# A change to a kernel

A Trainium2 kernel in raw Bass. Each change is traced through the code before it is run; then its result is given, and at the end why.

## The inputs

From the reference program:

~~~python
kernel_name = 'mk_adaln_d1_jaxref_r8_2aa181'
~~~

The reference program's inputs, by name, type and shape:

~~~text
L0_attn_x: float32 [8, 256, 512]
L0_attn_codes_attn: int32 [4, 512, 512]
L0_attn_scales_attn: float32 [4, 512, 8]
L0_attn_codes_gu: int32 [2, 1792, 512]
L0_attn_scales_gu: float32 [2, 1792, 8]
L0_attn_codes_down: int32 [512, 1792]
L0_attn_scales_down: float32 [512, 28]
L0_attn_lora_A_h: float32 [6, 16, 512]
L0_attn_lora_A_down: float32 [16, 1792]
L0_attn_lora_B_attn: float32 [4, 512, 16]
L0_attn_lora_B_gu: float32 [2, 1792, 16]
L0_attn_lora_B_down: float32 [512, 16]
L0_ffn_W_gate: float16 [1792, 512]
L0_ffn_W_up: float16 [1792, 512]
L0_ffn_W_down: float16 [512, 1792]
L0_c: float32 [8, 512]
L0_wmod: float32 [512, 3072]
~~~

## The kernel

This version passes the check below. Parts that the changes do not touch are left out, as marked.

~~~python
import concourse.bass as bass
from concourse import mybir
from contextlib import ExitStack
P = 128
NB, SEQ, H, I, R = 8, 256, 512, 1792, 16
T = NB * SEQ
KT = H // P
MT = I // P
TG, GT = 4, 512
TT = T // P
BLOCK = 64
UNIT = 12 * P
HALF = MT // 2
EPS = 1e-5
SHIFT = [-0.035814154893159866, -3.722414255142212, -0.4697154462337494, -3.2984719276428223,
         -1.0957497358322144, -2.6926143169403076, -1.9447404146194458]
OFFSET = [0.011445658281445503, 0.013174708932638168, 0.15736202895641327, 0.17014329135417938,
          0.338535875082016, 0.3751530349254608, 0.3761288821697235]
LEAD = 0.0039697647687094795
NF = len(SHIFT)
WS = 256.0
MS = 64.0
HS = 1.0 / 16.0
def adaln_kernel(nc, x, codes_attn, scales_attn, codes_gu, scales_gu, codes_down, scales_down,
                 lora_A_h, lora_A_down, lora_B_attn, lora_B_gu, lora_B_down,
                 W_gate, W_up, W_down, cond, wmod, gates_dram, out):
    f32, f16, i32 = mybir.dt.float32, mybir.dt.float16, mybir.dt.int32
# ... lines 28 to 32 left out
    with ctx:
        def sb(name, nbytes):
            return ctx.enter_context(nc.sbuf_tensor(name, [P, nbytes // 4], f32))
        def view(region, at, dt, n):
            size = 2 if dt == f16 else 4
            v = region[:, at // 4:(at + n * size) // 4]
            return v if dt == f32 else v.bitcast(dt)
        def sem(name):
            return ctx.enter_context(nc.semaphore(name))
        HID = sb("hidden_region", HALF * 2 * T * 2)
        X1 = sb("x1_region", TT * 2 * KT * P * 2)
        Z = sb("z_region", TT * H * 4)
        WD = sb("down_weights_region", MT * 2 * H * 2)
        DQ = sb("dequant_region", 5 * UNIT * 4)
        NAT = sb("natural_region", 2 * UNIT * 2)
# ... lines 48 to 63 stand in the diff
        z = view(Z, 0, f32, TT * H).rearrange("p (t n) -> p t n", t=TT)
        hid = view(HID, 0, f16, HALF * 2 * T).rearrange("p (m a n) -> p m a n", m=HALF, a=2)
        hid2 = view(HID, 0, f16, MT * 2 * GT).rearrange("p (m a n) -> p m a n", m=MT, a=2)
        WdT = view(WD, 0, f16, MT * 2 * H).rearrange("p (m a n) -> p m a n", m=MT, a=2)
# ... lines 68 to 70 left out
        acc = view(DQ, 3 * UNIT * 4, f32, 2 * UNIT).rearrange("p (s n) -> p s n", s=2)
        nat = view(NAT, 0, f16, 2 * UNIT).rearrange("p (a n) -> p a n", a=2)
        srow = view(SR, 0, f32, 2 * GT).rearrange("p (s n) -> p s n", s=2)
        A_gu = view(LSH, 0, f16, 2 * H)
        B_dn = view(LSH, 2 * H * 2, f16, H)
        codesZ = view(Z, 0, i32, 2 * UNIT).rearrange("p (s n) -> p s n", s=2)
        codesW = view(WD, 0, i32, 2 * UNIT).rearrange("p (s n) -> p s n", s=2)
        xin = view(Z, 2 * UNIT * 4, f32, 4 * 2 * H).rearrange("p (s j n) -> p s j n", s=4, j=2)
        hmod1 = view(Z, 2 * UNIT * 4 + 4 * 4096, f32, 2 * H).rearrange("p (k n) -> p k n", k=KT)
        WoT = view(HID, 32768, f16, 2 * 4 * H).rearrange("p (a o n) -> p a o n", a=2, o=4)
        M1T = view(HID, 40960, f16, 4 * 2 * H).rearrange("p (k a n) -> p k a n", k=4, a=2)
        qkvS = view(HID, 49152, f16, 2 * 2 * H).rearrange("p (s a n) -> p s a n", s=2, a=2)
        raw_sa = view(HID, 53248, f32, 128).rearrange("p (m t s) -> p m t s", m=4, t=4)
        raw_sg = view(HID, 53760, f32, 224).rearrange("p (g m s) -> p g m s", g=2, m=MT)
        raw_sd = view(HID, 54656, f32, 112).rearrange("p (t m s) -> p t m s", t=4, m=MT)
        sc_o = view(HID, 55104, f32, 32)
        sc_q = view(HID, 55232, f32, 96).rearrange("p (t m s) -> p t m s", t=4, m=3)
        rawA = view(HID, 0, f32, 6 * H + I)
        rawB = view(HID, 19456, f32, 48 * R).rearrange("p (t r) -> p t r", t=48)
        Bst = view(HID, 22528, f16, 48 * 96).rearrange("p (t c) -> p t c", t=48)
        A_at = view(WTR, 0, f16, 4 * H)
        B_at = view(WTR, 4096, f16, 4 * H)
        wm = view(X1, 0, f32, 2 * 4 * H).rearrange("p (s k n) -> p s k n", s=2, k=4)
        rows = view(X1, 16384, f32, 6 * H).rearrange("p (j n) -> p j n", j=6)
# ... lines 95 to 101 stand in the diff
        hmod2 = view(SR, 4096, f32, 2 * H).rearrange("p (k n) -> p k n", k=KT)
        ffn_nat = view(NAT, 0, f16, 2 * UNIT).rearrange("p (s n) -> p s n", s=2)
        F_gu = view(DQ, 0, f16, MT * 2 * H).rearrange("p (m g n) -> p m g n", m=MT, g=2)
        F_d = view(WD, 0, f16, MT * H).rearrange("p (m n) -> p m n", m=MT)
        orow = view(WTR, 0, f32, 2 * H).rearrange("p (s n) -> p s n", s=2)
        gateB = view(WTR, 4096, f32, 2 * H).rearrange("p (s n) -> p s n", s=2)
        bank = [ctx.enter_context(nc.psum_tensor(f"bank{i}", [P, 512], f32)) for i in range(8)]
        gate_bank, up_bank, prep_bank, out_bank = bank[0:2], bank[2:4], bank[4:6], bank[4:6]
        d_bank, ln_bank, fold_bank = bank[0:2], bank[6:8], bank[0:4]
        ffn_gu_bank = bank[2][:, :].bitcast(f16)
        ffn_d_bank = bank[3][:, 0:256].bitcast(f16)
        stack_clear, ident_ready, lora_b_in, lora_a_in, scales_in, cond_in = map(
# ... lines 114 to 129 stand in the diff
        g_done, u_done, silu_done, hid_mul, hid_hi, hid_lo = map(
            sem, ["g_done", "u_done", "silu_done", "hid_mul", "hid_hi", "hid_lo"])
        d_done, z_evac, y_step, x2_done, xg_in = map(
            sem, ["d_done", "z_evac", "y_step", "x2_done", "xg_in"])
        ffn_in = [sem("ffn_in0"), sem("ffn_in1")]
        ffn_T, ffn_gu_out, ffn_d_out = map(sem, ["ffn_T", "ffn_gu_out", "ffn_d_out"])
        gateb_in, o_done, o_mul, out_ready = map(sem, ["gateb_in", "o_done", "o_mul", "out_ready"])
        out_dma = [sem("out_dma0"), sem("out_dma1")]
        def wait(eng, s, value):
            if isinstance(value, int) and value <= 0:
# ... lines 140 to 145 stand in the diff
            def load_x(b):
                if b >= 4:
                    sp.wait_ge(ln_T, b - 3)
# ... lines 149 to 156 stand in the diff
                    src = codes_attn[3, 0:3 * P].rearrange("(t p) n -> p t n", p=P)
                elif q == 1:
                    src = codes_attn[3, 3 * P:4 * P].rearrange("(t p) n -> p t n", p=P)
                else:
                    src = codes_attn[0:3, (q - 2) * P:(q - 1) * P].rearrange("m p n -> p m n")
                n = 1 if q == 1 else 3
                sp.dma_start(codesZ[:, q % 2, 0:n * H].rearrange("p (t n) -> p t n", t=n), src)\
                    .then_inc(codes_in[q % 2], 16)
            def load_mlp(m, p, codes, first):
# ... lines 166 to 169 left out
                sp.dma_start(codes[:, p, 0:2 * H].rearrange("p (g n) -> p g n", g=2),
                             codes_gu[:, bass.ds(m * P, P)].rearrange("g p n -> p g n"))\
                    .then_inc(codes_in[p], 16)
                sp.dma_start(codes[:, p, 2 * H:3 * H].rearrange("p (t n) -> p t n", t=4),
                             codes_down[:, bass.ds(m * P, P)].rearrange("(t p) n -> p t n", p=P))\
                    .then_inc(codes_in[p], 16)
            def load_wmod(n, j):
                if n >= 2:
                    sp.wait_ge(mod_done, n - 1)
                sp.dma_start(wm[:, n % 2], wmod[:, j * H:(j + 1) * H].rearrange("(k p) n -> p k n", p=P))\
# ... lines 180 to 195 stand in the diff
                         scales_down.rearrange("(t p) s -> p t s", p=P)).then_inc(scales_mlp_in, 16)
            load_x(2)
            load_x(3)
            load_attn(4)
            sp.wait_ge(clamp_step, 8)
            sp.dma_start(gates_dram[0], rows[0:NB, 2]).then_inc(gates_out, 16)
            sp.dma_start(gates_dram[1], rows[0:NB, 5]).then_inc(gates_out, 16)
# ... lines 203 to 233 left out
            def store(tg):
                for j in range(4):
                    sp.wait_ge(out_ready, 4 * tg + j + 1)
                    sp.dma_start(out_rows[bass.ds(tg * GT + j * P, P)], orow[:, j % 2]).then_inc(out_dma[j % 2], 16)
            sp.wait_ge(x2_done, TT)
# ... lines 239 to 241 left out
                load_gate(tg + 1)
            store(3)
            sp.wait_ge(out_dma[0], 16 * TT // 2)
            sp.wait_ge(out_dma[1], 16 * TT // 2)
# ... lines 246 to 251 stand in the diff
                               pattern=[[-1, P]], channel_multiplier=1).then_inc(ident_ready, 1)
            def low_a(dst, src):
                pool.tensor_tensor(dst, src, dst, ALU.subtract).then_inc(a_ready, 1)
            def ln_power(c, n):
                pool.wait_ge(ln_var, c + 1)
                pool.tensor_tensor(rstd[:, 0:n], varpe[:, 0:n], minus_half[:, 0:n], ALU.pow).then_inc(ln_rstd, 1)
            def ln_low(L, b, dst, hmod):
                pool.wait_ge(ln_hi, L + 1)
                view4 = dst[:, bass.ds(2 * b, 2)].rearrange("p j a k n -> p a k j n")
                pool.tensor_tensor(view4[:, 1], hmod.rearrange("p k (j n) -> p k j n", j=2), view4[:, 0],
                                   ALU.subtract).then_inc(ln_lo, 1)
            def natural_low(q, p, n):
                pool.wait_ge(nat_hi, q + 1)
                t = n // 3 if n == UNIT else 0
                for c in range(3):
# ... lines 267 to 272 stand in the diff
            def mlp_tile(m, p, slot, finish):
                for tg in range(TG):
                    hidden_low(4 * m + tg, tg % 2, hid[:, slot, :, tg * GT:(tg + 1) * GT])
# ... lines 276 to 302 stand in the diff
            ln_low(6, 6, hT, hmod1)
            ln_low(7, 7, hT, hmod1)
            natural_low(Q0, 0, UNIT)
            with pool.Fori(0, 3) as i:
                mlp_tile(2 * i, 0, 2 * i, True)
                mlp_tile(2 * i + 1, 1, 2 * i + 1, True)
            mlp_tile(6, 0, 6, True)
# ... lines 310 to 320 left out
            with pool.Fori(0, TG) as tg:
                with pool.Fori(0, MT // 2) as i:
                    for s in range(2):
# ... lines 324 to 352 stand in the diff
                     else [0, 3, 4, 5, 6, 7][q])
                act.activation(nat[:, 0, 0:n], acc[:, p, 0:n], ACT.Copy).then_inc(nat_hi, 1)
            def stack(g, bk, n, dst):
                act.wait_ge(lora_T, g + 1)
                act.activation(dst, bk[0:96, 0:n * 64].bitcast(f16).rearrange("p (t n) -> p t n", t=n),
                               ACT.Copy).then_inc(lora_out, 1)
            def prep_high(j, bk, dst, src=None):
                act.wait_ge(prep_done, j + 1)
                act.activation(dst, bk[:, :] if src is None else src(bk), ACT.Copy).then_inc(prep_hi, 1)
# ... lines 362 to 373 left out
            def silu(n, s):
                act.wait_ge(g_done, n + 1)
                wait(act, hid_lo, n - 1)
                return act.activation(srow[:, s], gate_bank[s][:, :], ACT.Silu,
                                      scale=1.0 / WS)
            def hidden_high(n, s, dst):
                act.wait_ge(hid_mul, n + 1)
                act.activation(dst[:, 0], srow[:, s], ACT.Copy).then_inc(hid_hi, 1)
            act.wait_ge(codes_in[0], 16)
            for i in range(NF):
                square(0, 0, i, codesZ, UNIT)
                if i == 1:
# ... lines 386 to 423 stand in the diff
                    stack(3, bank[7], 6, loraM[0:96, 8:14, 0:128])
                if ot == 2:
                    stack(4, bank[6], 8, loraM[0:96, 0:8, 128:256])
                    stack(5, bank[7], 6, loraM[0:96, 8:14, 128:256])
                if ot == 3:
                    stack(6, bank[6], 4, B_dn[0:96].rearrange("p (t n) -> p t n", t=4))
# ... lines 430 to 437 stand in the diff
            def x1_high(tg, k):
                act.wait_ge(x1_done, 4 * tg + k + 1)
                act.activation(x1T[:, 4 * tg:4 * tg + 4, 0, k], bank[k % 2][:, :].rearrange("p (t n) -> p t n", t=4),
# ... lines 441 to 448 stand in the diff
            square(Q0, 0, 2, codesZ, UNIT)
            x1_high(0, 3)
            ln_modulate(4, 4, 0, hT, hmod1)
            x1_high(1, 0)
            square(Q0, 0, 3, codesZ, UNIT)
            x1_high(1, 1)
            ln_modulate(5, 5, 0, hT, hmod1)
            x1_high(1, 2)
# ... lines 457 to 462 stand in the diff
            ln_modulate(7, 7, 0, hT, hmod1)
            x1_high(2, 2)
            square(Q0, 0, 6, codesZ, UNIT)
# ... lines 466 to 473 stand in the diff
            prep_high(J0, prep_bank[0], WT[:, 0, 0, 0])
            square(Q1, 1, 2, codesZ, UNIT)
            x1_high(3, 3)
# ... lines 477 to 508 left out
            mlp_tile(0, 0, 0, True, True, codesZ)
            mlp_tile(1, 1, 1, True, True, codesZ)
            with act.Fori(1, 3) as i:
# ... lines 512 to 519 stand in the diff
                    act.activation(z[:, 2 * b + j], d_bank[j][:, :], ACT.Copy, scale=1.0 / (WS * HS))\
                        .then_inc(z_evac, 1)
            mlp_tile(7, 1, 0, True, True, codesW)
# ... lines 523 to 558 left out
        def _(dve):
            dve.memset(Bst[:, :, :], 0.0).then_inc(stack_clear, 1)
            K = LEAD * WS
            dve.wait_ge(scales_in, 16)
            dve.tensor_scalar(sc_o.rearrange("p (t s) -> p t s", t=4), raw_sa[:, 3], K, None, ALU.mult)
            dve.tensor_scalar(sc_q.rearrange("p t m s -> p m t s"), raw_sa[:, 0:3], K, None, ALU.mult)\
                .then_inc(scales_ready, 1)
            def linear(q, p, codes, scale, n):
                wait(dve, nat_lo, 3 * (q - 1))
                dve.scalar_tensor_tensor(acc[:, p, 0:n].rearrange("p (s c) -> p s c", c=BLOCK),
# ... lines 569 to 577 stand in the diff
                                         ALU.add, ALU.mult).then_inc(sq_used, 1)
            def prep_low(j, bk, dst, hi, src=None):
                dve.wait_ge(prep_hi, j + 1)
                dve.tensor_tensor(dst, bk[:, :] if src is None else src(bk), hi, ALU.subtract).then_inc(prep_evac, 1)
            def ln_statistics(c, tiles):
                n = len(tiles)
                for t in range(n):
                    last = dve.bn_stats(stats[:, t], tiles[t])
                last.then_inc(ln_stat, 1)
                dve.wait_ge(ln_stat, 2 * c + 1)
                for t in range(n):
                    last = dve.bn_aggr(moments[:, t], stats[:, t])
# ... lines 590 to 592 left out
            def ln_normalise(c, L, tiles, dst):
                dve.wait_ge(ln_rstd, c + 1)
                for t in range(len(tiles)):
                    last = dve.tensor_scalar(dst[t], tiles[t], moments[:, t, 0:1], rstd[:, t:t + 1],
                                             ALU.subtract, ALU.mult)
                    if t % 2:
                        last.then_inc(ln_xn, 1)
                dve.wait_ge(ln_xn, L + len(tiles) // 2)
            def x_tiles(c):
                return [xin[:, (2 * c + t // 2) % 4, t % 2] for t in range(4)]
            def ln_first(c):
                for b in (2 * c, 2 * c + 1):
                    dve.wait_ge(x_in[b % 4], 16 * (b // 4 + 1))
# ... lines 606 to 616 stand in the diff
                dve.scalar_tensor_tensor(clamp[0:NB, 1], g, -1.0, g, ALU.mult, ALU.max).then_inc(clamp_step, 1)
                dve.wait_ge(clamp_step, 4 * c + 2)
                dve.tensor_scalar(clamp[0:NB, 1], clamp[0:NB, 1], 0.25, None, ALU.max).then_inc(clamp_step, 1)
                dve.wait_ge(clamp_step, 4 * c + 3)
                dve.scalar_tensor_tensor(g, clamp[0:NB, 0], -1.0, clamp[0:NB, 1], ALU.add, ALU.mult)\
                    .then_inc(clamp_step, 1)
# ... lines 623 to 629 stand in the diff
            dve.tensor_copy(csT.rearrange("p k b -> p (k b)"), bank[7][:, 0:4 * NB]).then_inc(cs_ready, 1)
            product(0, 0, 1, UNIT)
            dve.wait_ge(lora_a_in, 16 * 7)
            dve.tensor_copy(A_at[0:96], rawA[0:96, 0:4 * H]).then_inc(a_hi, 1)
            dve.tensor_copy(A_gu[0:96], rawA[0:96, 4 * H:6 * H]).then_inc(a_hi, 1)
            dve.tensor_copy(loraM[0:96, :, 256:384], rawA[0:96, 6 * H:].rearrange("p (m n) -> p m n", m=MT))\
                .then_inc(a_hi, 1)
# ... lines 637 to 720 stand in the diff
            for k in range(KT):
# ... lines 722 to 729 stand in the diff
            prep_low(J0, prep_bank[0], WT[:, 0, 0, 1], WT[:, 0, 0, 0])
            product(Q1, 1, 1, UNIT)
            x1_low(3, 3)
# ... lines 733 to 818 left out
                    output(tg, j)
            group(0)
            with dve.Fori(1, TG) as tg:
# ... lines 822 to 828 stand in the diff
            last.then_inc(cs_T, 1)
            def lora_transpose(g, bk, t0, n):
# ... lines 831 to 840 stand in the diff
            def three_passes(dst, lhs, rhs, first, end):
                pe.matmul(dst, lhs[0], rhs[0], start=first, stop=False)
                pe.matmul(dst, lhs[0], rhs[1], start=False, stop=False)
                return pe.matmul(dst, lhs[1], rhs[0], start=False, stop=end)
            def prep(j, bk, blocks):
                wait(pe, prep_evac, j - 1)
                for c, (cols, rowf, colf) in enumerate(blocks):
                    dst = bk[:, c * P:(c + 1) * P]
                    pe.matmul(dst, nat[:, 0, cols], ident, start=True, stop=False)
                    pe.matmul(dst, nat[:, 1, cols], ident, start=False, stop=False)
                    last = pe.matmul(dst, rowf, colf, start=False, stop=True)
                last.then_inc(prep_done, 1)
            def prep_wo(q, t, ot):
                prep(ot, prep_bank[ot % 2],
                     [(slice(t * H + o * P, t * H + (o + 1) * P), A_at[0:96, 3 * H + o * P:3 * H + (o + 1) * P],
                       B_at[0:96, 3 * H + ot * P:3 * H + (ot + 1) * P]) for o in range(4)])
            def prep_qkv(ot):
                bk = prep_bank[ot % 2]
                pe.wait_ge(nat_lo, 3 * (3 + ot))
                pe.wait_ge(prep_evac, 3 + ot)
                for m in range(3):
                    pe.matmul(bk[:, :], ident, nat[:, 0, m * H:(m + 1) * H], start=(m == 0), stop=False)
                    pe.matmul(bk[:, :], ident, nat[:, 1, m * H:(m + 1) * H], start=False, stop=False)
                    last = pe.matmul(bk[:, :], B_at[0:96, m * H + ot * P:m * H + (ot + 1) * P],
                                     A_at[0:96, m * H:(m + 1) * H], start=False, stop=(m == 2))
                last.then_inc(prep_done, 1)
            def fold(ot):
# ... lines 868 to 877 stand in the diff
                for k in range(KT):
                    for j in range(2):
                        at = (k % 2) * SEQ + j * P
                        last = pe.transpose(ln_bank[k // 2][:, at:at + P], src[:, j, k * P:(k + 1) * P], identF)
                last.then_inc(ln_T, 1)
            pe.wait_ge(bst_ready, 1)
            pe.wait_ge(bst_hi, 2)
# ... lines 885 to 914 stand in the diff
                    lora_transpose(3, bank[7], 24, 6)
                elif ot == 2:
                    pe.wait_ge(lora_out, 4)
                    lora_transpose(4, bank[6], 30, 8)
                    lora_transpose(5, bank[7], 38, 6)
                else:
                    pe.wait_ge(lora_out, 6)
# ... lines 922 to 929 stand in the diff
            ln_transpose(3, xin[:, 3])
            def prep_mlp(m, p, t):
                j = J0 + 3 * m + t
                pe.wait_ge(nat_lo, 3 * (Q0 + m) + t + 1)
                lm = loraM[:, m]
                if t < 2:
                    blocks = [(slice(t * H + k * P, t * H + (k + 1) * P),
                               A_gu[0:96, t * H + k * P:t * H + (k + 1) * P], lm[0:96, t * P:(t + 1) * P])
                              for k in range(KT)]
                else:
                    blocks = [(slice(2 * H + o * P, 2 * H + (o + 1) * P), lm[0:96, 256:384],
# ... lines 941 to 1090 left out
~~~

## The check

Each version is built for the chip and then run in the instruction-level simulator with its race detector on. The run must end, and the outputs must be finite and agree with the reference within bounds. A version can fail by a data race, a semaphore race, a deadlock, NaN or inf, wrong values, a read of memory that it has not written, or a refusal by the build. The simulator fills memory that was never written with NaN and refuses most reads of bytes that still belong to an earlier tile.

## Change 1, to the kernel above

~~~diff
--- before.py
+++ after.py
@@ -48,16 +48,17 @@
         WTR = sb("weights_region", 2 * 2 * 2 * H * 2)
         SR = sb("scratch_region", 8192)
         LSH = sb("lora_shared_region", (2 * H + H) * 2)
-        CST = sb("constants_region", 512 + 256 + 256 + 512 + 1344 + 192)
+        CST = sb("constants_region", 512 + 3 * 256 + 512 + 1344 + 224)
         identF = view(CST, 0, f32, P)
         ident = view(CST, 512, f16, P)
         identS = view(CST, 768, f16, P)
-        modT = view(CST, 1024, f32, NB * 16).rearrange("p (b c) -> p b c", b=NB)
-        sc_gu = view(CST, 1536, f32, MT * 24).rearrange("p (m s) -> p m s", m=MT)
-        small = view(CST, 2880, f32, 48)
+        identK = view(CST, 1024, f16, P)
+        modT = view(CST, 1280, f32, NB * 16).rearrange("p (b c) -> p b c", b=NB)
+        sc_gu = view(CST, 1792, f32, MT * 24).rearrange("p (m s) -> p m s", m=MT)
+        small = view(CST, 3136, f32, 56)
         stats = small[:, 0:24].rearrange("p (t s) -> p t s", t=4)
         moments = small[:, 24:32].rearrange("p (t s) -> p t s", t=4)
-        varpe, rstd, minus_half = small[:, 32:36], small[:, 36:40], small[:, 40:44]
+        varpe, rstd, minus_half, offset0 = small[:, 32:36], small[:, 36:40], small[:, 40:44], small[:, 44:45]
         def acts(region):
             return view(region, 0, f16, TT * 2 * KT * P).rearrange("p (t a k n) -> p t a k n", t=TT, a=2, k=KT)
         hT, x1T, h2T = acts(HID), acts(X1), acts(X1)
@@ -95,7 +96,6 @@
         clamp = view(X1, 28672, f32, 2 * H).rearrange("p (s n) -> p s n", s=2)
         crow = view(SR, 4096, f32, H)
         csT = view(SR, 6144, f32, 4 * NB).rearrange("p (k b) -> p k b", k=4)
-        mrow = srow
         xr = view(WTR, 0, f32, 2 * H).rearrange("p (j n) -> p j n", j=2)
         gateA = view(WTR, 4096, f32, H)
         xn2 = view(SR, 0, f32, 2 * H).rearrange("p (j n) -> p j n", j=2)
@@ -114,16 +114,16 @@
             sem, ["stack_clear", "ident_ready", "lora_b_in", "lora_a_in", "scales_in", "cond_in"])
         bst_hi, bst_ready, lora_T, lora_out, a_hi, a_ready, scales_ready, scales_mlp_in = map(
             sem, ["bst_hi", "bst_ready", "lora_T", "lora_out", "a_hi", "a_ready", "scales_ready", "scales_mlp_in"])
-        silu_c, cs_T, cs_ready, mod_done, row_done, modT_T, modT_ready, clamp_step, gates_out = map(
-            sem, ["silu_c", "cs_T", "cs_ready", "mod_done", "row_done", "modT_T", "modT_ready",
+        silu_c, cs_T, cs_ready, mod_done, row_done, modT_ready, clamp_step, gates_out = map(
+            sem, ["silu_c", "cs_T", "cs_ready", "mod_done", "row_done", "modT_ready",
                   "clamp_step", "gates_out"])
         wmod_in = [sem("wmod_in0"), sem("wmod_in1")]
         codes_in = [sem("codes_in0"), sem("codes_in1")]
         x_in = [sem(f"x_in{s}") for s in range(4)]
-        sq_ready, lin_done, sq_used, chain, nat_hi, nat_lo = map(
-            sem, ["sq_ready", "lin_done", "sq_used", "chain", "nat_hi", "nat_lo"])
+        sq_ready, lead_sq, lead_sum, lead_done, lin_done, sq_used, nat_hi, nat_lo = map(
+            sem, ["sq_ready", "lead_sq", "lead_sum", "lead_done", "lin_done", "sq_used", "nat_hi", "nat_lo"])
         prep_done, prep_hi, prep_evac = map(sem, ["prep_done", "prep_hi", "prep_evac"])
-        fold_done, m_step, m_hi, m_lo = map(sem, ["fold_done", "m_step", "m_hi", "m_lo"])
+        fold_done, m_hi, m_lo = map(sem, ["fold_done", "m_hi", "m_lo"])
         ln_stat, ln_var, ln_rstd, ln_xn, ln_T, ln_mod, ln_hi, ln_lo = map(
             sem, ["ln_stat", "ln_var", "ln_rstd", "ln_xn", "ln_T", "ln_mod", "ln_hi", "ln_lo"])
         x1_done, x1_hi, x1_lo = map(sem, ["x1_done", "x1_hi", "x1_lo"])
@@ -140,6 +140,12 @@
                 return
             eng.wait_ge(s, value)
         Q0, J0 = 6, 8
+        LEADS = 7
+        def squares(q):
+            if isinstance(q, int) and q <= LEADS:
+                return NF * q - max(q - 1, 0)
+            return NF * q - LEADS
+        CODES_IN = [16, 16, 32, 32, 48, 48, 80, 80]
         block = ctx.enter_context(nc.Block())
         @block.sync
         def _(sp):
@@ -149,8 +155,11 @@
                 sp.dma_start(xin[:, b % 4], x_rows[b * SEQ:(b + 1) * SEQ].rearrange("(j p) n -> p j n", p=P))\
                     .then_inc(x_in[b % 4], 16)
             def slot_free(q):
-                wait(sp, sq_ready, 7 * (q - 1))
-                wait(sp, lin_done, q - 1)
+                if not isinstance(q, int):
+                    sp.wait_ge(sq_used, NF * (q - 1))
+                elif q >= 2:
+                    sp.wait_ge(sq_ready, squares(q - 1))
+                    sp.wait_ge(sq_used, NF * (q - 2) + 1)
             def load_attn(q):
                 slot_free(q)
                 if q == 0:
@@ -180,16 +189,27 @@
                     .then_inc(wmod_in[n % 2], 16)
             sp.dma_start(raw_sa, scales_attn.rearrange("m (t p) s -> p m t s", p=P)).then_inc(scales_in, 16)
             load_attn(0)
+            sp.dma_start(crow[0:NB], cond).then_inc(cond_in, 16)
+            sp.dma_start(rawB[:, 0:16].rearrange("p (m t) r -> p m t r", m=4),
+                         lora_B_attn.rearrange("m (t p) r -> p m t r", p=P)).then_inc(lora_b_in, 16)
+            sp.dma_start(rawB[:, 16:44].rearrange("p (g t) r -> p g t r", g=2),
+                         lora_B_gu.rearrange("g (t p) r -> p g t r", p=P)).then_inc(lora_b_in, 16)
+            sp.dma_start(rawB[:, 44:48], lora_B_down.rearrange("(t p) r -> p t r", p=P)).then_inc(lora_b_in, 16)
+            load_attn(1)
             load_wmod(0, 0)
+            for m in range(6):
+                sp.dma_start(rawA[0:96, m * H:(m + 1) * H], lora_A_h[m].unsqueeze(0).broadcast_to([6, R, H]))\
+                    .then_inc(lora_a_in, 16)
+            sp.dma_start(rawA[0:96, 6 * H:6 * H + I], lora_A_down.unsqueeze(0).broadcast_to([6, R, I]))\
+                .then_inc(lora_a_in, 16)
+            load_wmod(1, 1)
             load_x(0)
             load_x(1)
-            load_attn(1)
-            load_wmod(1, 1)
+            load_attn(2)
             load_wmod(2, 3)
-            load_attn(2)
             load_wmod(3, 4)
+            load_attn(3)
             load_wmod(4, 2)
-            load_attn(3)
             load_wmod(5, 5)
             sp.dma_start(raw_sg, scales_gu.rearrange("g (m p) s -> p g m s", p=P)).then_inc(scales_mlp_in, 16)
             sp.dma_start(raw_sd.rearrange("p t m s -> p t (m s)"),
@@ -246,6 +266,7 @@
         @block.gpsimd
         def _(pool):
             pool.memset(minus_half, -0.5)
+            pool.memset(offset0, OFFSET[0])
             pool.memset(identF, 0.0).then_inc(ident_ready, 1)
             pool.wait_ge(ident_ready, 1)
             pool.affine_select(out=identF, in_=identF, compare_op=ALU.not_equal, fill=1.0, base=0,
@@ -267,6 +288,14 @@
                     part = slice(c * t, (c + 1) * t) if t else slice(c * P, n if c == 2 else (c + 1) * P)
                     pool.tensor_tensor(nat[:, 1, part], acc[:, p, part], nat[:, 0, part], ALU.subtract)\
                         .then_inc(nat_lo, 1)
+            def lead(q, p, scale, n):
+                pool.wait_ge(lead_sq, q)
+                pool.tensor_tensor(acc[:, p, 0:n], acc[:, p, 0:n], offset0.broadcast_to([P, n]), ALU.add)\
+                    .then_inc(lead_sum, 1)
+                pool.wait_ge(lead_sum, q)
+                blocks = acc[:, p, 0:n].rearrange("p (s c) -> p s c", c=BLOCK)
+                pool.tensor_tensor(blocks, blocks, scale.unsqueeze(2).broadcast_to([P, n // BLOCK, BLOCK]),
+                                   ALU.mult).then_inc(lead_done, 1)
             def hidden_low(n, s, dst):
                 pool.wait_ge(hid_hi, n + 1)
                 pool.tensor_tensor(dst[:, 1], srow[:, s], dst[:, 0], ALU.subtract).then_inc(hid_lo, 1)
@@ -276,27 +305,34 @@
                     if finish and tg == 0:
                         natural_low(Q0 + m + 1, 1 - p, UNIT)
             grp = slice(32, 48)
-            ln_power(0, 4)
-            pool.wait_ge(ln_rstd, 1)
+            pool.wait_ge(scales_ready, 1)
+            lead(1, 1, sc_o[:, 24:32], H)
             pool.wait_ge(a_hi, 3)
+            pool.wait_ge(lead_done, 1)
             low_a(A_at[grp], rawA[grp, 0:4 * H])
-            pool.wait_ge(a_ready, 1)
-            natural_low(0, 0, UNIT)
-            pool.wait_ge(nat_lo, 3)
             low_a(A_gu[grp], rawA[grp, 4 * H:6 * H])
             low_a(loraM[grp, :, 256:384], rawA[grp, 6 * H:].rearrange("p (m n) -> p m n", m=MT))
             pool.wait_ge(a_ready, 3)
+            ln_power(0, 4)
+            natural_low(0, 0, UNIT)
+            lead(2, 0, sc_q[:, 0].rearrange("p m s -> p (m s)"), UNIT)
             natural_low(1, 1, H)
+            lead(3, 1, sc_q[:, 1].rearrange("p m s -> p (m s)"), UNIT)
             ln_low(0, 0, hT, hmod1)
             natural_low(2, 0, UNIT)
+            lead(4, 0, sc_q[:, 2].rearrange("p m s -> p (m s)"), UNIT)
             ln_low(1, 1, hT, hmod1)
-            for ot in range(1, 4):
-                natural_low(2 + ot, ot % 2, UNIT)
-                if ot == 3:
-                    ln_power(1, 4)
+            natural_low(3, 1, UNIT)
+            lead(5, 1, sc_q[:, 3].rearrange("p m s -> p (m s)"), UNIT)
+            natural_low(4, 0, UNIT)
+            pool.wait_ge(scales_ready, 2)
+            lead(6, 0, sc_gu[:, 0], UNIT)
+            natural_low(5, 1, UNIT)
+            ln_power(1, 4)
             ln_low(2, 2, hT, hmod1)
             ln_low(3, 3, hT, hmod1)
             ln_power(2, 4)
+            lead(7, 1, sc_gu[:, 1], UNIT)
             ln_low(4, 4, hT, hmod1)
             ln_power(3, 4)
             ln_low(5, 5, hT, hmod1)
@@ -324,29 +360,26 @@
                         hidden_low(4 * MT + tg * MT + 2 * i + s, s, hid2[:, 2 * i + s])
         @block.scalar
         def _(act):
-            act.dma_start(crow[0:NB], cond).then_inc(cond_in, 16)
-            act.dma_start(rawB[:, 0:16].rearrange("p (m t) r -> p m t r", m=4),
-                          lora_B_attn.rearrange("m (t p) r -> p m t r", p=P)).then_inc(lora_b_in, 16)
-            for m in range(6):
-                act.dma_start(rawA[0:96, m * H:(m + 1) * H], lora_A_h[m].unsqueeze(0).broadcast_to([6, R, H]))\
-                    .then_inc(lora_a_in, 16)
-            act.dma_start(rawB[:, 16:44].rearrange("p (g t) r -> p g t r", g=2),
-                          lora_B_gu.rearrange("g (t p) r -> p g t r", p=P)).then_inc(lora_b_in, 16)
-            act.dma_start(rawB[:, 44:48], lora_B_down.rearrange("(t p) r -> p t r", p=P)).then_inc(lora_b_in, 16)
-            act.dma_start(rawA[0:96, 6 * H:6 * H + I], lora_A_down.unsqueeze(0).broadcast_to([6, R, I]))\
-                .then_inc(lora_a_in, 16)
             act.wait_ge(ident_ready, 2)
             act.activation(ident, identF, ACT.Copy).then_inc(ident_ready, 1)
             act.activation(identS, identF, ACT.Copy, scale=WS * HS).then_inc(ident_ready, 1)
+            act.activation(identK, identF, ACT.Copy, scale=3.0 * WS / HS).then_inc(ident_ready, 1)
             act.wait_ge(cond_in, 16)
             act.activation(crow[0:NB], crow[0:NB], ACT.Silu).then_inc(silu_c, 1)
             def square(q, p, i, codes, n):
-                if i == 0:
+                if isinstance(q, int) and 0 < q <= LEADS and i <= 3:
+                    act.wait_ge(sq_used, NF * q + i - 3)
+                elif i == 0:
                     wait(act, sq_used, NF * q)
                 elif i >= 3:
                     act.wait_ge(sq_used, NF * q + i - 2)
                 act.activation(sq[:, i % 3, 0:n], codes[:, p, 0:n], ACT.Square, bias=SHIFT[i], scale=0.25)\
                     .then_inc(sq_ready, 1)
+            def lead_square(q, p, n):
+                act.wait_ge(codes_in[p], CODES_IN[q])
+                wait(act, nat_lo, 3 * (q - 1))
+                act.activation(acc[:, p, 0:n], codesZ[:, p, 0:n], ACT.Square, bias=SHIFT[0], scale=0.25)\
+                    .then_inc(lead_sq, 1)
             def natural_high(q, p, n):
                 act.wait_ge(sq_used, NF * (q + 1))
                 wait(act, prep_done, (J0 + 3 * (q - Q0)) if not isinstance(q, int) or q >= Q0
@@ -386,38 +419,39 @@
                     act.wait_ge(lora_b_in, 48)
                     act.wait_ge(stack_clear, 1)
                     act.activation(Bst[:, :, 0:R], rawB[:, :, :], ACT.Copy, scale=WS).then_inc(bst_hi, 1)
+                if i == 4:
+                    lead_square(1, 1, H)
                 if i == 2:
                     act.activation(Bst[:, :, 32:32 + R], rawB[:, :, :], ACT.Copy, scale=WS).then_inc(bst_hi, 1)
             stack(0, bank[0], 8, B_at[0:96, 0:1024].rearrange("p (t n) -> p t n", t=8))
             stack(1, bank[1], 8, B_at[0:96, 1024:2048].rearrange("p (t n) -> p t n", t=8))
-            act.wait_ge(codes_in[1], 16)
-            square(1, 1, 0, codesZ, H)
-            natural_high(0, 0, UNIT)
             for i in range(1, NF):
                 square(1, 1, i, codesZ, H)
-            act.wait_ge(codes_in[0], 16 * 2)
-            square(2, 0, 0, codesZ, UNIT)
-            for t in range(3):
-                prep_high(t, prep_bank[t % 2], WoT[:, 0, :, t * P:(t + 1) * P],
-                          lambda bk: bk[:, :].rearrange("p (o n) -> p o n", o=4))
-            natural_high(1, 1, H)
+                if i == 2:
+                    natural_high(0, 0, UNIT)
+            lead_square(2, 0, UNIT)
             for ot in range(4):
                 p = ot % 2
-                if ot > 0:
-                    act.wait_ge(codes_in[p], 16 * (ot // 2 + 2))
-                for i in range(1 if ot == 0 else 0, NF):
+                for i in range(1, NF):
                     square(2 + ot, p, i, codesZ, UNIT)
-                    if ot > 0 and i == 0:
+                    if ot == 0 and i < 4:
+                        prep_high(i - 1, prep_bank[(i - 1) % 2], WoT[:, 0, :, (i - 1) * P:i * P],
+                                  lambda bk: bk[:, :].rearrange("p (o n) -> p o n", o=4))
+                    if ot == 0 and i == 3:
+                        natural_high(1, 1, H)
+                    if ot > 0 and i == 1:
                         natural_high(1 + ot, 1 - p, UNIT)
-                    if ot == 1 and i == 1:
+                    if ot == 1 and i == 2:
                         ln_modulate(1, 1, 0, hT, hmod1)
-                    if i == 3 and ot == 0:
+                    if i == 4:
+                        lead_square(3 + ot, 1 - p, UNIT)
+                    if i == 5 and ot == 0:
                         prep_high(3, prep_bank[1], WoT[:, 0, :, 3 * P:4 * P],
                                   lambda bk: bk[:, :].rearrange("p (o n) -> p o n", o=4))
-                    elif i == 3:
+                    elif i == 4:
                         prep_high(3 + ot, prep_bank[1 - p], qkvS[:, 1 - p, 0])
                 if ot == 0:
-                    act.wait_ge(modT_ready, 1)
+                    act.wait_ge(modT_ready, 4)
                     ln_modulate(0, 0, 0, hT, hmod1)
                 if ot == 1:
                     stack(2, bank[6], 8, loraM[0:96, 0:8, 0:128])
@@ -430,8 +464,9 @@
             natural_high(5, 1, UNIT)
             prep_high(7, prep_bank[1], qkvS[:, 1, 0])
             for ht in range(KT):
-                act.wait_ge(m_step, ht + 1)
-                act.activation(M1T[:, ht, 0], mrow[:, ht % 2], ACT.Copy).then_inc(m_hi, 1)
+                act.wait_ge(fold_done, ht + 1)
+                act.activation(M1T[:, ht, 0], fold_bank[ht][:, :], ACT.Copy, scale=MS / (3.0 * WS * WS))\
+                    .then_inc(m_hi, 1)
             ln_modulate(2, 2, 0, hT, hmod1)
             ln_modulate(3, 3, 0, hT, hmod1)
             act.wait_ge(gates_out, 32)
@@ -441,8 +476,6 @@
                                ACT.Copy, scale=1.0 / MS).then_inc(x1_hi, 1)
             Q1 = Q0 + 1
             x1_high(0, 0)
-            act.wait_ge(codes_in[0], 48 + 32)
-            square(Q0, 0, 0, codesZ, UNIT)
             x1_high(0, 1)
             square(Q0, 0, 1, codesZ, UNIT)
             x1_high(0, 2)
@@ -457,6 +490,7 @@
             square(Q0, 0, 4, codesZ, UNIT)
             x1_high(1, 3)
             ln_modulate(6, 6, 0, hT, hmod1)
+            lead_square(Q1, 1, UNIT)
             x1_high(2, 0)
             square(Q0, 0, 5, codesZ, UNIT)
             x1_high(2, 1)
@@ -466,8 +500,6 @@
             x1_high(2, 3)
             natural_high(Q0, 0, UNIT)
             x1_high(3, 0)
-            act.wait_ge(codes_in[1], 48 + 32)
-            square(Q1, 1, 0, codesZ, UNIT)
             x1_high(3, 1)
             square(Q1, 1, 1, codesZ, UNIT)
             x1_high(3, 2)
@@ -512,8 +544,8 @@
                 mlp_tile(2 * i, 0, 2 * i, True, True, codesZ)
                 mlp_tile(2 * i + 1, 1, 2 * i + 1, True, True, codesZ)
             mlp_tile(6, 0, 6, True, True, codesZ)
-            act.wait_ge(sq_ready, NF * (Q0 + 9))
-            act.wait_ge(lin_done, Q0 + 9)
+            act.wait_ge(sq_ready, squares(Q0 + 9))
+            act.wait_ge(lin_done, Q0 + 9 - LEADS)
             with act.Fori(0, NB) as b:
                 for j in range(2):
                     act.wait_ge(d_done, 2 * b + j + 1)
@@ -569,9 +601,15 @@
                                          codes[:, p, 0:n].rearrange("p (s c) -> p s c", c=BLOCK), -7.0,
                                          scale.unsqueeze(2).broadcast_to([P, n // BLOCK, BLOCK]),
                                          ALU.add, ALU.mult).then_inc(lin_done, 1)
-                dve.wait_ge(lin_done, q + 1)
+                dve.wait_ge(lin_done, q + 1 if isinstance(q, int) and q == 0 else q + 1 - LEADS)
             def product(q, p, i, n):
-                dve.wait_ge(sq_ready, NF * q + i + 1)
+                if i == 0 and isinstance(q, int) and 0 < q <= LEADS:
+                    dve.wait_ge(lead_done, q)
+                    dve.scalar_tensor_tensor(acc[:, p, 0:n], codesZ[:, p, 0:n], -7.0, acc[:, p, 0:n],
+                                             ALU.add, ALU.mult).then_inc(sq_used, 1)
+                    return
+                lead = 1 if isinstance(q, int) and 0 < q <= LEADS else 0
+                dve.wait_ge(sq_ready, squares(q) + i + 1 - lead)
                 if i > 0:
                     dve.wait_ge(sq_used, NF * q + i)
                 dve.scalar_tensor_tensor(acc[:, p, 0:n], sq[:, i % 3, 0:n], OFFSET[i], acc[:, p, 0:n],
@@ -606,11 +644,7 @@
                 ln_statistics(c, x_tiles(c))
             def mod_row(n, j):
                 dve.wait_ge(mod_done, n + 1)
-                src = ln_bank[n % 2][0:NB, :]
-                if j in (1, 4):
-                    dve.tensor_scalar(rows[0:NB, j], src, 1.0, None, ALU.add).then_inc(row_done, 1)
-                else:
-                    dve.tensor_copy(rows[0:NB, j], src).then_inc(row_done, 1)
+                dve.tensor_copy(rows[0:NB, j], ln_bank[n % 2][0:NB, :]).then_inc(row_done, 1)
             def clamp_gate(c, j):
                 g = rows[0:NB, j]
                 dve.tensor_scalar(clamp[0:NB, 0], g, 0.0, 2.0, ALU.is_ge, ALU.mult).then_inc(clamp_step, 1)
@@ -623,7 +657,7 @@
                 dve.wait_ge(clamp_step, 4 * c + 4)
             wo_view = lambda bk: bk[:, :].rearrange("p (o n) -> p o n", o=4)
             dve.wait_ge(scales_ready, 1)
-            dve.wait_ge(codes_in[0], 16)
+            dve.wait_ge(codes_in[0], CODES_IN[0])
             linear(0, 0, codesZ, sc_o[:, 0:24], UNIT)
             product(0, 0, 0, UNIT)
             dve.wait_ge(cs_T, 1)
@@ -637,84 +671,64 @@
             dve.wait_ge(bst_hi, 1)
             dve.scalar_tensor_tensor(Bst[:, :, 64:64 + R], rawB[:, :, :], WS, Bst[:, :, 0:R], ALU.mult, ALU.subtract)\
                 .then_inc(bst_ready, 1)
-            product(0, 0, 2, UNIT)
-            ln_first(0)
-            product(0, 0, 3, UNIT)
-            ln_normalise(0, 0, x_tiles(0), x_tiles(0))
-            mod_row(0, 0)
-            product(0, 0, 4, UNIT)
-            product(0, 0, 5, UNIT)
-            mod_row(1, 1)
-            product(0, 0, 6, UNIT)
-            dve.wait_ge(codes_in[1], 16)
-            linear(1, 1, codesZ, sc_o[:, 24:32], H)
+            for i in range(2, NF):
+                product(0, 0, i, UNIT)
             for i in range(NF):
                 product(1, 1, i, H)
-            mod_row(2, 3)
-            dve.wait_ge(codes_in[0], 16 * 2)
-            linear(2, 0, codesZ, sc_q[:, 0].rearrange("p m s -> p (m s)"), UNIT)
-            for t in range(3):
-                prep_low(t, prep_bank[t % 2], WoT[:, 1, :, t * P:(t + 1) * P], WoT[:, 0, :, t * P:(t + 1) * P], wo_view)
+            ln_first(0)
             for ot in range(4):
                 p = ot % 2
-                if ot > 0:
-                    dve.wait_ge(codes_in[p], 16 * (ot // 2 + 2))
-                    linear(2 + ot, p, codesZ, sc_q[:, ot].rearrange("p m s -> p (m s)"), UNIT)
                 for i in range(NF):
                     product(2 + ot, p, i, UNIT)
-                    if i == 1 and ot == 0:
-                        mod_row(3, 4)
+                    if ot == 0 and i in (0, 1, 2):
+                        prep_low(i, prep_bank[i % 2], WoT[:, 1, :, i * P:(i + 1) * P],
+                                 WoT[:, 0, :, i * P:(i + 1) * P], wo_view)
+                    if ot == 0 and i == 1:
+                        dve.wait_ge(mod_done, 4)
+                        src = bank[3][:, 0:NB * 16].rearrange("p (g h c b) -> p h g c b", g=2, h=2, b=NB)
+                        dst = modT.rearrange("p b (g h c) -> p h g c b", g=2, h=2)
+                        for g in range(2):
+                            dve.tensor_copy(dst[:, 0, g], src[:, 0, g]).then_inc(modT_ready, 1)
+                            dve.tensor_scalar(dst[:, 1, g], src[:, 1, g], 1.0, None, ALU.add).then_inc(modT_ready, 1)
+                    if ot == 0 and i == 2:
+                        ln_normalise(0, 0, x_tiles(0), x_tiles(0))
+                    if i == 3 and ot == 0:
+                        prep_low(3, prep_bank[1], WoT[:, 1, :, 3 * P:4 * P], WoT[:, 0, :, 3 * P:4 * P], wo_view)
+                    elif i == 3:
+                        prep_low(3 + ot, prep_bank[1 - p], qkvS[:, 1 - p, 1], qkvS[:, 1 - p, 0])
                     if i == 4 and ot == 0:
                         mod_row(4, 2)
                     if i == 5 and ot == 0:
                         mod_row(5, 5)
-                    if i == 5 and ot == 0:
-                        dve.wait_ge(modT_T, 1)
-                        dve.tensor_copy(modT, bank[3][:, 0:NB * 16].rearrange("p (c b) -> p b c", b=NB))\
-                            .then_inc(modT_ready, 1)
-                    if i == 3 and ot == 0:
-                        prep_low(3, prep_bank[1], WoT[:, 1, :, 3 * P:4 * P], WoT[:, 0, :, 3 * P:4 * P], wo_view)
-                    elif i == 3:
-                        prep_low(3 + ot, prep_bank[1 - p], qkvS[:, 1 - p, 1], qkvS[:, 1 - p, 0])
                 if ot == 1:
-                    dve.wait_ge(row_done, 6)
+                    dve.wait_ge(row_done, 2)
                     clamp_gate(0, 2)
                     clamp_gate(1, 5)
+                    dve.wait_ge(scales_mlp_in, 32)
+                    dve.tensor_scalar(sc_gu[:, :, 0:16].rearrange("p m (g s) -> p g m s", g=2), raw_sg, K, None,
+                                      ALU.mult)
+                    dve.tensor_scalar(sc_gu[:, :, 16:24].rearrange("p m (t s) -> p t m s", t=4), raw_sd, K, None,
+                                      ALU.mult).then_inc(scales_ready, 1)
             ln_first(1)
-            dve.wait_ge(scales_mlp_in, 32)
-            dve.tensor_scalar(sc_gu[:, :, 0:16].rearrange("p m (g s) -> p g m s", g=2), raw_sg, K, None, ALU.mult)
-            dve.tensor_scalar(sc_gu[:, :, 16:24].rearrange("p m (t s) -> p t m s", t=4), raw_sd, K, None,
-                              ALU.mult).then_inc(scales_ready, 1)
+            prep_low(7, prep_bank[1], qkvS[:, 1, 1], qkvS[:, 1, 0])
             ln_normalise(1, 2, x_tiles(1), x_tiles(1))
-            prep_low(7, prep_bank[1], qkvS[:, 1, 1], qkvS[:, 1, 0])
             for ht in range(KT):
-                dve.wait_ge(fold_done, 1)
-                if ht >= 2:
-                    dve.wait_ge(m_lo, ht - 1)
-                dve.tensor_scalar(mrow[:, ht % 2], fold_bank[ht][:, :], MS / (3.0 * WS * WS), None, ALU.mult)\
-                    .then_inc(chain, 1)
-                dve.wait_ge(chain, ht + 1)
-                blk = mrow[:, ht % 2, ht * P:(ht + 1) * P]
-                dve.scalar_tensor_tensor(blk, identF, MS, blk, ALU.mult, ALU.add).then_inc(m_step, 1)
                 dve.wait_ge(m_hi, ht + 1)
-                dve.tensor_tensor(M1T[:, ht, 1], mrow[:, ht % 2], M1T[:, ht, 0], ALU.subtract).then_inc(m_lo, 1)
+                dve.scalar_tensor_tensor(M1T[:, ht, 1], fold_bank[ht][:, :], MS / (3.0 * WS * WS), M1T[:, ht, 0],
+                                         ALU.mult, ALU.subtract).then_inc(m_lo, 1)
             def x1_low(tg, k):
                 dve.wait_ge(x1_hi, 4 * tg + k + 1)
                 dve.scalar_tensor_tensor(x1T[:, 4 * tg:4 * tg + 4, 1, k],
                                          bank[k % 2][:, :].rearrange("p (t n) -> p t n", t=4), 1.0 / MS,
                                          x1T[:, 4 * tg:4 * tg + 4, 0, k], ALU.mult, ALU.subtract).then_inc(x1_lo, 1)
             Q1 = Q0 + 1
-            dve.wait_ge(scales_ready, 2)
             for tg in range(2):
                 x1_low(tg, 0)
                 ln_first(2 + tg)
                 x1_low(tg, 1)
                 ln_normalise(2 + tg, 4 + 2 * tg, x_tiles(2 + tg), x_tiles(2 + tg))
                 x1_low(tg, 2)
-                if tg == 0:
-                    dve.wait_ge(codes_in[0], 48 + 32)
-                    linear(Q0, 0, codesZ, sc_gu[:, 0], UNIT)
-                else:
+                if tg == 1:
                     product(Q0, 0, 1, UNIT)
                 x1_low(tg, 3)
                 product(Q0, 0, 2 * tg, UNIT)
@@ -722,8 +736,6 @@
                 x1_low(2, k)
                 product(Q0, 0, 3 + k, UNIT)
             x1_low(3, 0)
-            dve.wait_ge(codes_in[1], 48 + 32)
-            linear(Q1, 1, codesZ, sc_gu[:, 1], UNIT)
             x1_low(3, 1)
             product(Q1, 1, 0, UNIT)
             x1_low(3, 2)
@@ -822,7 +834,7 @@
                 group(tg)
         @block.tensor
         def _(pe):
-            pe.wait_ge(ident_ready, 4)
+            pe.wait_ge(ident_ready, 5)
             pe.wait_ge(silu_c, 1)
             for k in range(KT):
                 last = pe.transpose(bank[7][:, k * NB:(k + 1) * NB], crow[0:NB, k * P:(k + 1) * P], identF[0:NB, 0:NB])
@@ -831,10 +843,16 @@
                 for t in range(n):
                     last = pe.transpose(bk[0:96, t * 64:(t + 1) * 64].bitcast(f16), Bst[:, t0 + t], ident)
                 last.then_inc(lora_T, 1)
+            def mod_columns(n):
+                pe.wait_ge(wmod_in[n % 2], 16 * (n // 2 + 1))
+                for c in range(KT):
+                    for k in range(KT):
+                        at = (4 * n + c) * NB
+                        last = pe.matmul(bank[3][:, at:at + NB], wm[:, n % 2, k, c * P:(c + 1) * P], csT[:, k],
+                                         start=(k == 0), stop=(k == 3))
+                last.then_inc(mod_done, 1)
             def mod_rows(n):
                 pe.wait_ge(wmod_in[n % 2], 16 * (n // 2 + 1))
-                if n >= 2:
-                    pe.wait_ge(row_done, n - 1)
                 for k in range(KT):
                     last = pe.matmul(ln_bank[n % 2][0:NB, :], csT[:, k], wm[:, n % 2, k], start=(k == 0), stop=(k == 3))
                 last.then_inc(mod_done, 1)
@@ -868,10 +886,12 @@
                 pe.wait_ge(prep_evac, 5 + ot)
                 for ht in range(KT):
                     cols = slice(ht * P, (ht + 1) * P)
+                    if ot == 3:
+                        pe.matmul(fold_bank[ht][:, cols], identS, identK, start=False, stop=False)
                     last = three_passes(fold_bank[ht][:, :], [qkvS[:, ot % 2, 0, cols], qkvS[:, ot % 2, 1, cols]],
                                         [WoT[:, 0, ot], WoT[:, 1, ot]], ot == 0, ot == 3)
-                if ot == 3:
-                    last.then_inc(fold_done, 1)
+                    if ot == 3:
+                        last.then_inc(fold_done, 1)
             def ln_transpose(L, src):
                 pe.wait_ge(ln_xn, L + 1)
                 wait(pe, ln_mod, L)
@@ -885,30 +905,24 @@
             lora_transpose(0, bank[0], 0, 8)
             lora_transpose(1, bank[1], 8, 8)
             pe.wait_ge(cs_ready, 1)
-            mod_rows(0)
-            mod_rows(1)
+            mod_columns(0)
+            mod_columns(1)
+            mod_columns(2)
+            mod_columns(3)
+            mod_rows(4)
+            mod_rows(5)
             pe.wait_ge(lora_out, 2)
             pe.wait_ge(a_ready, 1)
             pe.wait_ge(nat_lo, 3)
-            for t in range(2):
+            for t in range(3):
                 prep_wo(0, t, t)
-            mod_rows(2)
-            prep_wo(0, 2, 2)
             pe.wait_ge(nat_lo, 6)
             prep_wo(1, 0, 3)
-            mod_rows(3)
-            pe.wait_ge(row_done, 4)
-            for c, j in enumerate([0, 1, 3, 4]):
-                for k in range(KT):
-                    at = (4 * c + k) * NB
-                    last = pe.transpose(bank[3][:, at:at + NB], rows[0:NB, j, k * P:(k + 1) * P], identF[0:NB, 0:NB])
-            last.then_inc(modT_T, 1)
-            mod_rows(4)
-            mod_rows(5)
             for ot in range(4):
                 if ot == 0:
-                    pe.wait_ge(row_done, 6)
+                    pe.wait_ge(row_done, 2)
                     ln_transpose(0, xin[:, 0])
+                    ln_transpose(1, xin[:, 1])
                 elif ot == 1:
                     pe.wait_ge(ln_mod, 2)
                     lora_transpose(2, bank[6], 16, 8)
@@ -922,8 +936,7 @@
                     lora_transpose(6, bank[6], 44, 4)
                 prep_qkv(ot)
                 if ot == 0:
-                    ln_transpose(1, xin[:, 1])
-                    pe.wait_ge(modT_ready, 1)
+                    pe.wait_ge(modT_ready, 4)
                 fold(ot)
             pe.wait_ge(lora_out, 7)
             ln_transpose(2, xin[:, 2])
~~~

### Trace

1. Inventory, in diff order.
- CST grows; `identK` and `offset0` are added; `modT`, `sc_gu` and `small` move.
- `mrow`, `modT_T`, `chain` and `m_step` go; `lead_sq`, `lead_sum` and `lead_done` come.
- `squares`, `CODES_IN` and a new `slot_free` appear.
- SP DMA order changes, taking over ScalarE's loads.
- Pool gains `lead` and a new instruction order.
- ScalarE gains `lead_square`, new square waits, and M1T read straight from PSUM.
- VectorE drops `linear` for q=1..7, reads `modT` from bank 3, and simplifies the M1T low half.
- PE gains `mod_columns` (bank 3) and an identity matmul in `fold`; `ln_transpose(1)` moves.

2. Space. HID 57344, X1 32768, Z 32768, WD 28672, DQ 30720, NAT 6144, WTR 8192, SR 8192, LSH 3072 and CST 3360 sum to 211232 bytes. The Trainium skill's SBUF page gives about 208 KiB usable, so about 1,600 bytes remain. Inside CST: identK 1024..1280, modT to 1792, sc_gu (1344) to 3136, small 56*4 to 3360. No overlap.

3. Do the square counts still match? `squares(1)`=7, `squares(2)`=13, `squares(7)`=43 and `squares(8)`=49. Issued: 7 for q=0, then 6 each for q=1..7, giving 49. `product(1,1,1)` waits 7+1+1-1=8, the first square of q=1. The slot i%3=1 for q=1, i=1 was last read by product(0,4), which is sq_used 5; the wait is 7+1-3=5. For q=8, `lin_done` is awaited at 2, after linear(0) and linear(8). All consistent.

4. May codesZ be overwritten early? `load_attn(4)` waits sq_ready 19 (7+6+6, through q=2) and sq_used 15 (product(2,0), the last VectorE reader of that slot). `CODES_IN[6]`=80 is 48 from three attention loads plus two MLP loads. VectorE no longer waits on `codes_in` for q=1..7, but it waits `lead_done`, behind `lead_sq`, behind ScalarE's `codes_in` wait. Ordered. The placement of MLP load 0 on SP is in left-out lines.

5. Is acc free when `lead_square` writes it? For q=2 it waits nat_lo 3, which is natural_low(0) finished on acc[0]; that low followed natural_high(0). Free. Pool's add and multiply are separated by `lead_sum`. `offset0` is set on Pool ahead of the `ident_ready` increment that Pool waits on.

6. Values. Old: (sq+OFFSET0)*((codes-7)*scale). New: (codes-7)*((sq+OFFSET0)*scale). Same product. The identity term: identS 16 times identK 12288 is 196608 = 3*256*256, scaled by MS/(3*WS*WS) to MS. 12288 is exact in f16. It lands in an already started group, so it accumulates.

7. Bank 3: `mod_columns` runs its groups one after another, each closed before the next start. The skill's PSUM page says a start clears bits, not data, so finished columns survive. VectorE reads after mod_done 4 and `fold` waits modT_ready 4, so no collision. The `(g h c b)` order gives n=2g+h, and h=1 gets +1.0 for j=1 and 4, as before.

8. Early progress, first trips. Pool's lead(1) needs lead_sq 1, given after square(0,4), which needs sq_used 2: reachable. Pool then takes ln_power(0), needing ln_var 1 from `ln_first(0)`, which VectorE reaches after products 0 and 1 with only lead_done 1. natural_low(0), lead(2), natural_low(1) and lead(3) match ScalarE's natural_high(0), lead_square(2), natural_high(1) and lead_square(3). A middle trip, ot=1: natural_high(2) at i=1, ln_modulate(1) at i=2 and lead_square(4) at i=4 match Pool's ln_low(0), natural_low(2), lead(4). On the printed waits, this flows.

9. Last trip: where does lead(7) sit? Pool's printed order is:
`ln_power(2, 4)`
`lead(7, 1, sc_gu[:, 1], UNIT)`
`ln_low(4, 4, hT, hmod1)`
`ln_power(3, 4)`
lead(7) opens with `pool.wait_ge(lead_sq, q)`, so lead_sq 7. The increments come one per lead_square for q=1..7, so the seventh is `lead_square(Q1, 1, UNIT)`. ScalarE issues that after square(Q0,0,4), x1_high(1,3) and ln_modulate(6). Can ScalarE get there while Pool stands at lead(7)?

10. ScalarE's `square(Q0, 0, 4, ...)` has q=6, i=4, so it takes the `i >= 3` branch and waits sq_used 42+4-2=44. Products of q=0..5 give 42; product(6,0) gives 43; product(6,1) must give 44.

11. VectorE in the `tg` loop: at tg=0 it does x1_low(0,0), ln_first(2), x1_low(0,1), ln_normalise(2), x1_low(0,2), x1_low(0,3), then product(Q0,0,0): sq_used 43. At tg=1 it does x1_low(1,0), ln_first(3), x1_low(1,1), then `ln_normalise(2 + tg, ...)` with c=3, which waits ln_rstd 4. Only after that comes `product(Q0, 0, 1, UNIT)`.

12. ln_rstd increments come from `ln_power`, one each for c=0,1,2,3. The fourth is ln_power(3), queued on Pool behind lead(7). The circle closes: Pool lead(7) needs lead_square(7); ScalarE's queue holds it behind square(6,4), needing sq_used 44; VectorE's product(6,1) is behind ln_normalise(3), needing ln_rstd 4; Pool's ln_power(3) is behind lead(7). The skill's PSUM page states that the ScalarE, VectorE and GpSimd queues are strict FIFO, so nothing overtakes. No timing avoids it.

13. Was this circle new? Before, Pool had no wait between ln_power(2) and ln_low(4), so ln_power(3) did not depend on ScalarE's second MLP unit. The added lead(7) creates it. No left-out line can add an eighth `lead_sq` source among the printed engine orders around these calls.

14. Weighing. Counts, values, space, bank 3 and buffer reuse hold on the printed lines. The four-edge wait cycle is made wholly of printed waits and is met on every schedule, once all operands before it have been computed. Forecast: the run stops with Pool on lead_sq 7, ScalarE on sq_used 44 and VectorE on ln_rstd 4.

Verdict before the run: it deadlocks (chance of passing: 3 in 100).

### Result

The version failed with a data race.

~~~text
PsumBankConflict: PSUM bank conflict (core 0): DVE READ(bank5) and the earlier Activation READ(bank5) both use PSUM bank 5, partitions 0-31, and nothing orders them: the earlier instruction is Activation instruction #36 and engine DVE is only synchronized with Activation instructions through #34.
Prior Instruction I-902 : ACT Activation wait:S[prep_done]>=4 out=[dt.float16@hidden_region_set+16768:[[28672, 128], [512, 4], [1, 128]]] in=[dt.float32@bank5_set:[[512, 128], [1, 512]], 0, 1, 0] func=ActivationFunctionType.Copy  update:S[prep_hi]++1
Current Instruction I-2133 : DVE TensorTensor wait:S[prep_hi]>=4 out=[dt.float16@hidden_region_set+18816:[[28672, 128], [512, 4], [1, 128]]] in=[dt.float32@bank5_set:[[512, 128], [1, 512]], dt.float16@hidden_region_set+16768:[[28672, 128], [512, 4], [1, 128]]] op=AluOpType.subtract  update:S[prep_evac]++1
~~~

## Trying a fix

Both lines of the message wait for `prep_hi` or `prep_done` at 4: I-902 is ScalarE's `prep_high(3, ...)` into `WoT`, and I-2133 is VectorE's `prep_low(3, ...)`. A wait for 4 should cover the fourth increment, but ScalarE gives one too many. At ot=0 the change tests `i == 5 and ot == 0` first and then `elif i == 4:`, so i=4 falls into the `elif` and runs `prep_high(3, prep_bank[1], qkvS[:, 1, 0])`. That raises `prep_hi` to 4, and the real one at i=5 raises it to 5. Formerly both branches tested i=3, so the `elif` was shut at ot=0. VectorE's branches still do. The repair must exclude ot=0 there, keeping the counts and the new placement. Steps 9 to 12 of the trace also hold a real cycle behind this: `lead(7, ...)` stands ahead of `ln_power(3, 4)`. It belongs after `ln_low(6, ...)`, matching `lead_square(Q1, 1, UNIT)` behind `ln_modulate(6, ...)`.

~~~diff
--- before.py
+++ after.py
@@ -333,9 +333,9 @@
             ln_low(3, 3, hT, hmod1)
             ln_power(2, 4)
-            lead(7, 1, sc_gu[:, 1], UNIT)
             ln_low(4, 4, hT, hmod1)
             ln_power(3, 4)
             ln_low(5, 5, hT, hmod1)
             ln_low(6, 6, hT, hmod1)
+            lead(7, 1, sc_gu[:, 1], UNIT)
             ln_low(7, 7, hT, hmod1)
             natural_low(Q0, 0, UNIT)
@@ -449,5 +449,5 @@
                         prep_high(3, prep_bank[1], WoT[:, 0, :, 3 * P:4 * P],
                                   lambda bk: bk[:, :].rearrange("p (o n) -> p o n", o=4))
-                    elif i == 4:
+                    elif i == 4 and ot > 0:
                         prep_high(3 + ot, prep_bank[1 - p], qkvS[:, 1 - p, 0])
                 if ot == 0:
~~~

With one `prep_high` per index, the fourth `prep_hi` increment is I-902 itself, so `prep_low(3, ...)` follows it. At ot=0 VectorE has given `sq_used` 18 before it waits, enough for ScalarE's i=5 square at 17. With `lead(7, ...)` later, `ln_power(3, 4)` frees `ln_normalise` and then `sq_used` 44. The remaining risk is the left-out order of SP's loads: `lead_square` now needs MLP codes earlier than the old squares did. Chance of passing: 80 in 100.

The patched version passed the check.

The run confirms that the data race is gone and that the patched version ends with right values; it was not run on a chip. The patch cures the fault by removing the stray call. It adds no wait and gives up none of the new `prep_high` placement; `lead(7, ...)` only stands later in Pool's queue. No run tested that move alone, so the deadlock it addresses rests on the printed waits.

## Why change 1 failed

Two engines on one PSUM bank and quadrant need an order between them, reads included, as the Trainium skill's PSUM page says. A wait for at least a count orders them only if the count cannot be reached without an increment that is given only once the copy that must come first is complete. An extra increment is safe when it is ordered after the wait, or after the increments that the wait counted. Here the stray one came before I-902 and could fill the count in its place; equal tests of `i` kept it out before. On a chip, overlapping reads can return wrong data with status 1004, and the low half could come from an unwritten high half. Second rule: in FIFO queues, a wait must not stand ahead of work that its own increment needs.

The trace in hindsight. Step 8 went wrong. It traced "A middle trip, ot=1", took only natural_high(1) and lead_square(3) from ScalarE's `ot` = 0 trip, and never listed that trip's `prep_high` calls at `i` = 4 and 5, so "On the printed waits, this flows" was not shown. That trip held five increments of `prep_hi` against VectorE's four `prep_low` calls. Step 14's claim that the counts hold is false for the same reason.

Steps 9 to 12 recount correctly, but that deadlock lies later than the race and was not run. The patched version lacks the cycle, since `lead(7, ...)` now follows `ln_power(3, 4)` and `ln_low(6, 6, hT, hmod1)`. Step 14's forecast and the verdict named it as how the run ends, which is false: the race in the `ot` = 0 trip ended the run first.

To carry over. When an `if`/`elif` pair that tested the same index is edited so that the tests use different indices, list the calls of the special trip (here `ot` = 0) one index at a time. Compare the producer's semaphore increments with the consumer's waits for that trip.
